# A change to a kernel

A Trainium2 kernel in raw Bass. Each change is traced through the code before it is run; then its result is given, and at the end why.

## The inputs

From the reference program:

~~~python
kernel_name = 'mk_seq_postln_d1_jaxref_r8_4d5402'
~~~

The reference program's inputs, by name, type and shape:

~~~text
L0_attn_x: float32 [16, 512, 128]
L0_attn_Win: float32 [772, 128]
L0_attn_conv_w: float32 [512, 4]
L0_attn_conv_b: float32 [512]
L0_attn_dt_bias: float32 [4]
L0_attn_A_log: float32 [4]
L0_attn_D: float32 [4]
L0_attn_norm_w: float32 [256]
L0_attn_Wout: float32 [128, 256]
L0_ffn_centroids: float32 [8, 128]
L0_ffn_W1: float32 [8, 128, 512]
L0_ffn_b1: float32 [8, 512]
L0_ffn_W2: float32 [8, 512, 128]
L0_ffn_b2: float32 [8, 128]
~~~

## The kernel

This version passes the check below. Parts that the changes do not touch are left out, as marked.

~~~python
from contextlib import ExitStack
import concourse.bass as bass
from concourse import mybir
from concourse.alu_op_type import AluOpType as ALU
F32 = mybir.dt.float32
BF16 = mybir.dt.bfloat16
I32 = mybir.dt.int32
U32 = mybir.dt.uint32
ACT = mybir.ActivationFunctionType
AX_X = mybir.AxisListType.X
P = 128
SEQS, TOKS = 16, 512
NC = TOKS // P
H, HD = 4, 64
DI = H * HD
CC = DI // P
XC = CC + 2
TAPS = 4
E, FF = 8, 512
FB = FF // P
EPS = 1e-5
PADN = 96
TOKENS = SEQS * TOKS
ROW = P + 2
REGION = TOKENS + P
TILES = 2 * TOKENS // P + E
SPARE = E * REGION
LOG_TERMS = (13, 11, 9, 7, 5, 3)
SP_STEPS = 13
# ... lines 30 to 35 stand in the diff
FIN = 4
class Seq:
    def __init__(self, half, off):
        self.half, self.off = half, off
        self.n = 2 * half + off
        self.par = off % 2
        self.use = half + off // 2
    def plus(self, d):
        return Seq(self.half, self.off + d)
def wait(eng, sem, value):
    if not isinstance(value, int) or value > 0:
        eng.wait_ge(sem, value)
def build(nc, t, out):
    ctx = ExitStack()
    with ctx:
        def sb(name, shape, dt=F32):
            return ctx.enter_context(nc.sbuf_tensor(name, shape, dt))
        def bank(name):
            return ctx.enter_context(nc.psum_tensor(name, [P, 512], F32))
        def sem(name):
            return ctx.enter_context(nc.semaphore(name))
# ... lines 57 to 73 left out
        ident = sb("ident", [P, P])
        upto = sb("upto", [P, P])
        after = sb("after", [P, P])
# ... lines 77 to 87 left out
        xT = sb("xT", [P, SEQS, TOKS])
        acc = sb("acc", [P, XC, TOKS])
        xc = [sb(f"xc{i}", [P, XC, TOKS]) for i in range(2)]
        sz = [sb(f"sz{i}", [P, CC, TOKS]) for i in range(2)]
# ... lines 92 to 98 stand in the diff
        Xdt = [sb(f"Xdt{i}", [P, DI]) for i in range(2)]
        Xdd = [sb(f"Xdd{i}", [P, DI]) for i in range(2)]
        Btok = [sb(f"Btok{i}", [P, P]) for i in range(2)]
        state = [sb(f"state{i}", [P, DI]) for i in range(2)]
# ... lines 103 to 134 left out
        pad_at = sb("pad_at", [P, E], I32)
        RING = 8
        xs = [sb(f"xs{i}", [P, ROW]) for i in range(RING)]
# ... lines 138 to 144 stand in the diff
                   for big in (xc[1], sz[1], xD[1], ysq, gt) for k in range(2)]
                + [xc[1][:, k, :].rearrange("p (c d) -> p c d", c=NC) for k in range(2, 4)]
                + [rowB[0][:, :, 0:P], rowB[1][:, :, 0:P]])
        v, ev = (M[0][:, 2 * k:2 * k + 2, :].rearrange("p h s -> p (h s)") for k in range(2))
        sp = ([M[1][:, 2 * k:2 * k + 2, :].rearrange("p h s -> p (h s)") for k in range(2)]
# ... lines 150 to 160 left out
        pl = [bank(f"pl{i}") for i in range(2)]
        p4 = bank("p4")
        p5 = bank("p5")
        p6 = bank("p6")
        p7 = bank("p7")
        w_in = sem("w_in")
        moe_w_in = sem("moe_w_in")
        a_log_in = sem("a_log_in")
        padding_zero = sem("padding_zero")
        const_ready = sem("const_ready")
        const_step = sem("const_step")
        pool_const = sem("pool_const")
        x_in = [sem(f"x_in{i}") for i in range(SEQS)]
# ... lines 174 to 196 stand in the diff
        spare_in = sem("spare_in")
        pads_known = sem("pads_known")
        pads_in = sem("pads_in")
        xs_in = [sem(f"xs_in{i}") for i in range(RING)]
        rows_out = [sem(f"rows_out{i}") for i in range(RING)]
        names_b = ("sT_psum", "w1e_ready", "h_psum", "hT_ready", "ye_psum", "ye_ready")
        biased = sem("biased")
        b2e_ready = sem("b2e_ready")
        (sT_psum, w1e_ready, h_psum, hT_ready, ye_psum, ye_ready) = [sem(n) for n in names_b]
        yy_in = [sem(f"yy_in{i}") for i in range(FIN)]
        fin_out = [sem(f"fin_out{i}") for i in range(FIN)]
        (moe_sum, fin_step, fve_ready, frs_ready, fnb_ready, fout_ready) = [
# ... lines 209 to 215 stand in the diff
            eng.wait_ge(const_ready, CONSTS)
            eng.wait_ge(sem, value)
        block = ctx.enter_context(nc.Block())
        x_seq = t["x"].rearrange("b (c p) d -> b p c d", p=P)
        out_seq = out.rearrange("b (c p) d -> b p c d", p=P)
        moe_seq = moe_rows.rearrange("(k b c p) d -> b p k c d", k=2, b=SEQS, p=P)
        def tokens(ap, n=H):
# ... lines 223 to 238 left out
        def _(dq):
# ... lines 240 to 246 left out
            def slot_dma(s, scan, project, route):
                if project:
                    q = s.plus(1)
                    wait(dq, x1_ready, NC * (q.n - 1))
                    dq.dma_start(xres[q.par][:, :, :], x_seq[q.n]).then_inc(xres_in[q.par], 16)
# ... lines 252 to 291 left out
            for i in range(FIN):
                dq.wait_ge(fin_out[i], 16 * SEQS // FIN)
        @block.tensor
        def _(pe):
            def project_block(q, k):
                if k == 0:
                    wait(pe, sz_ready, CC * (q.n - 1) + 1)
                else:
                    wait(pe, conv_done, XC * q.n + k - 1)
                pe.matmul(pj[k % 2][:, :], w_xbc[:, k * P:(k + 1) * P], xT[:, q.n, :],
                          start=True, stop=True).then_inc(proj_psum, 1)
            def z_block(q, k):
                if k > 0:
                    wait(pe, carried_ready, (NC - 1) * q.n)
                else:
# ... lines 307 to 318 stand in the diff
                wait(pe, xT_ready, q - 1)
                for c in range(NC):
                    mm = pe.transpose((p5, p7)[q % 2][:, c * P:(c + 1) * P], land[q][:, c, :], ident[:, :])
                mm.then_inc(xT_psum, 1)
            def enter_dt(q):
                pe.wait_ge(xT_ready, q + 1)
                o, first = (p6, 0) if q < G0 else (pl[1], G0)
                for c in range(NC):
                    at = ((q - first) * NC + c) * H
                    mm = pe.matmul(o[:, at:at + PADN], xT[:, q, c * P:(c + 1) * P], w_dt[:, :],
                                   start=True, stop=True, skip_group_check=True)
                mm.then_inc(dt_psum, 1)
            def sums(lo, hi, masks, done):
                for k, mask in enumerate(masks):
                    w = (hi - lo) * NC * H
                    mm = pe.matmul(p4[:, k * w:(k + 1) * w], mask[:, :], vals[:, lo:hi, 1, :],
                                   start=True, stop=True, skip_group_check=True)
                mm.then_inc(sums_psum, 1)
            def enter_all():
# ... lines 338 to 341 left out
                pe.wait_ge(const_ready, CONSTS)
# ... lines 343 to 347 left out
                for k in range(2, SEQS):
                    enter_x(k)
                    if k > 2:
                        enter_dt(k - 1)
                    if k == 4:
                        pe.wait_ge(a_ready, 1)
# ... lines 354 to 365 stand in the diff
                pe.wait_ge(xc_ready, XC * (q.n + 1))
                wait(pe, ms_ready, q.n)
                for c in range(NC):
                    tok = slice(c * P, (c + 1) * P)
                    mm = pe.matmul(p7[:, tok], xc[q.par][:, CC, tok], xc[q.par][:, CC + 1, tok],
                                   start=True, stop=True)
                mm.then_inc(G_psum, 1)
            def slot_pe(s, scan, project, route):
                q, r = s.plus(1), s.plus(-1)
                if not scan and project:
                    enter_all()
                    return
                for c in range(NC):
                    tok = slice(c * P, (c + 1) * P)
                    n = NC * s.n + c
# ... lines 381 to 387 stand in the diff
                        if c == 0:
                            wait(pe, x1_ready, NC * s.n)
                        for k in range(CC):
                            mm = pe.transpose(p5[:, k * P:(k + 1) * P], xc[s.par][:, k, tok], ident[:, :])
                        if c + 1 < NC:
                            mm = pe.transpose(p5[:, CC * P:(CC + 1) * P], xc[s.par][:, CC, tok], ident[:, :])
                        mm.then_inc(tr_psum, 1)
                        if c > 0:
                            pe.wait_ge(state_ready, (NC - 1) * s.n + c)
                            pe.matmul(p6[:, 0:DI], xc[s.par][:, CC + 1, tok], state[(c - 1) % 2][:, :],
# ... lines 398 to 403 stand in the diff
                        if c > 0:
                            pe.wait_ge(yv_ready, n)
                        for h in range(H):
                            half = slice((h % 2) * HD, (h % 2 + 1) * HD)
                            mm = pe.matmul(p7[half, (h // 2) * P:(h // 2 + 1) * P],
                                           Xdt[c % 2][:, h * HD:(h + 1) * HD], M[c % 2][:, h, :],
                                           start=(h < 2), stop=(c == 0), skip_group_check=True)
                        if c > 0:
                            pe.wait_ge(carried_ready, (NC - 1) * s.n + c)
                            for k in range(CC):
                                mm = pe.matmul(p7[:, k * P:(k + 1) * P], carried[:, k * P:(k + 1) * P],
                                               ident[:, :], start=False, stop=True, skip_group_check=True)
                        mm.then_inc(y_psum, 1)
                        if c + 1 < NC:
                            pe.wait_ge(Btok_ready, (NC - 1) * s.n + c + 1)
                            pe.wait_ge(Xdd_ready, (NC - 1) * s.n + c + 1)
                            if c == 0:
                                pe.wait_ge(sz_ready, CC * (s.n + 1))
                            pe.matmul(p6[:, DI:2 * DI], Btok[c % 2][:, :], Xdd[c % 2][:, :],
                                      start=True, stop=True).then_inc(state_psum, 1)
# ... lines 424 to 429 stand in the diff
                            mm = pe.transpose(p4[:, k * P:(k + 1) * P], rowA[r.par][:, k, 0:P], ident[:, :])
                        mm.then_inc(uT_psum, 1)
# ... lines 432 to 440 stand in the diff
                        for k in range(NC):
                            mm = pe.matmul(p4[:, k * PADN:(k + 1) * PADN], uT[:, k * P:(k + 1) * P],
                                           w_gate[:, :], start=True, stop=True)
                        mm.then_inc(logit_psum, 1)
                if project:
                    z_block(q, 0)
                if scan:
                    pe.wait_ge(sq_done, NC * (s.n + 1))
                    pe.wait_ge(yv_ready, NC * (s.n + 1))
                    for c in range(NC):
                        for k in range(CC):
                            mm = pe.matmul(p7[:, c * PADN:(c + 1) * PADN], ysq[:, k, c * P:(c + 1) * P],
                                           ones[:, 0:PADN], start=(k == 0), stop=(k == CC - 1))
                    mm.then_inc(ss_psum, 1)
                if scan:
                    pe.wait_ge(g_ready, NC * (s.n + 1))
                    pe.wait_ge(Xdt_ready, NC * (s.n + 1))
                    for c in range(NC):
                        for k in range(CC):
                            mm = pe.matmul(p5[:, c * P:(c + 1) * P], gt[:, k, c * P:(c + 1) * P],
                                           w_out[:, k, :], start=(k == 0), stop=(k == CC - 1))
                    mm.then_inc(out_psum, 1)
                if project:
                    inner_products(q)
                    z_block(q, 1)
                if route:
# ... lines 467 to 470 left out
                    pe.matmul(p4[:, 0:NC * E], before_b[:, :], picked, start=False, stop=True,
                              skip_group_check=True)
                    for k in range(1, NC):
                        mm = pe.matmul(p4[:, (k + 1) * E:(NC + 1) * E], ones_b[:, :], picked[:, 0:(NC - k) * E],
                                       start=False, stop=True, skip_group_check=True)
                    mm.then_inc(rank_psum, 1)
            slots(pe, slot_pe)
            pe.wait_ge(rank_read, SEQS)
            pe.wait_ge(table_ready, 1)
            pe.wait_ge(moe_w_in, 16 * MOE_W_LOADS)
            def transpose_rows(j, k, turn):
                pe.wait_ge(xs_in[k], 16 * (turn + 1))
                pe.transpose(pj[k % 2][:, 0:P], xs[k][:, 0:P], ident[:, :]).then_inc(sT_psum, 1)
            def up(j, k):
                pe.wait_ge(w1e_ready, j + 1)
                for f in range(FB):
                    mm = pe.matmul(pl[k % 2][:, f * P:(f + 1) * P], w1e[k % 2][:, f * P:(f + 1) * P],
                                   sT[k % 2][:, :], start=True, stop=True)
                mm.then_inc(h_psum, 1)
            def expert_of(j):
                return pe.value_load(table[0:1, 1, bass.ds(j, 1)], min_val=0, max_val=E - 1)
            def down(j, k, e):
# ... lines 493 to 495 left out
                for f in range(FB):
                    mm = pe.matmul(o[:, 0:P], hT[k % 2][:, f, :], w2[:, bass.ds(e, 1), f, :].rearrange("p e d -> p (e d)"),
# ... lines 498 to 523 left out
        def _(act):
# ... lines 525 to 532 left out
            def exp_exponents(n, c):
                act.wait_ge(diff_psum, n + 1)
                act.activation(pl[c % 2][:, :], pl[c % 2][:, :], ACT.Exp).then_inc(L_ready, 1)
            def enter_x(q):
                act.wait_ge(xT_psum, q + 1)
                act.copy(xT[:, q, :], (p5, p7)[q % 2][:, :]).then_inc(xT_ready, 1)
            def enter_dt(g, lo, hi):
                w = (hi - lo) * NC * H
                act.wait_ge(v_ready, g + 1)
                act.activation(ev[:, 0:w], v[:, 0:w], ACT.Abs).then_inc(abs_done, 1)
                act.wait_ge(abs_done, g + 1)
                act.activation(ev[:, 0:w], ev[:, 0:w], ACT.Exp, scale=-1.0).then_inc(ev_ready, 1)
            def decay(done, lo, hi, first, last):
                act.wait_ge(sums_psum, done)
                act.activation(vals[:, lo:hi, first:last, :],
                               p4[:, 0:(last - first) * (hi - lo) * NC * H].rearrange(
                                   "p (k n e) -> p n k e", k=last - first, e=NC * H),
                               ACT.Exp).then_inc(decays_ready, 1)
# ... lines 551 to 563 stand in the diff
                act.activation(acc[:, c, :], pj[c % 2][:, :], ACT.Identity, bias=conv_b[:, c:c + 1],
                               scale=conv_w[:, c, TAPS - 1:TAPS]).then_inc(tap0_done, 1)
            def activate(q, k):
                act.wait_ge(conv_done, XC * q.n + k + 1)
                wait(act, y_psum, NC * (q.n - 1))
                act.activation(xc[q.par][:, k, :], acc[:, k, :], ACT.Silu).then_inc(xc_ready, 1)
            def skip_part(q, k):
                act.wait_ge(xc_ready, XC * q.n + k + 1)
# ... lines 572 to 574 left out
            def gate_part(q, k):
                act.wait_ge(z_psum, CC * q.n + k + 1)
                wait(act, g_ready, NC * (q.n - 1))
                act.activation(sz[q.par][:, k, :], (pj[0], p6)[k][:, :], ACT.Silu).then_inc(sz_ready, 1)
            def enter_all():
# ... lines 580 to 582 left out
                enter_x(2)
                enter_dt(0, 0, G0)
                tap0(q, 0)
                tap0(q, 1)
                enter_x(3)
                enter_x(4)
                decay(1, 0, G0, 2, 5)
                set_current(q)
# ... lines 591 to 599 stand in the diff
                enter_x(13)
                activate(q, 2)
                enter_x(14)
                activate(q, 3)
                enter_x(15)
# ... lines 605 to 609 left out
            def square(s, c):
                act.wait_ge(yv_ready, NC * s.n + c + 1)
                wait(act, ss_psum, s.n)
                act.activation(ysq[:, :, c * P:(c + 1) * P], yv[c % 2][:, :, :],
                               ACT.Square).then_inc(sq_done, 1)
            def slot_act(s, scan, project, route):
# ... lines 616 to 619 left out
                for c in range(NC):
# ... lines 621 to 623 left out
                    if scan and c + 1 < NC:
                        act.wait_ge(tr_psum, n + 1)
                        wait(act, state_psum, (NC - 1) * s.n + c - 1)
                        act.copy(Btok[c % 2][:, :], p5[:, CC * P:(CC + 1) * P]).then_inc(Btok_ready, 1)
                    if scan and c == 0:
                        exp_exponents(n + 1, c + 1)
                    if route and c == 1:
                        act.wait_ge(shift_ready, r.n + 1)
                        act.wait_ge(rstd_ready, r.n + 1)
                        act.wait_ge(x1_ready, NC * (r.n + 1))
                        for k in range(NC):
                            act.activation(rowA[r.par][:, k, 0:P], rowA[r.par][:, k, 0:P], ACT.Identity,
                                           bias=shift[:, k:k + 1], scale=rstd[:, k:k + 1]).then_inc(u_ready, 1)
                    if project:
# ... lines 638 to 643 stand in the diff
                        decay(3, G0, SEQS, 4, 5)
                    if scan and c > 0:
                        square(s, c - 1)
                    if route and c == 1:
                        act.wait_ge(u_ready, NC * (r.n + 1))
                        act.wait_ge(uT_psum, r.n + 1)
                        act.copy(uT[:, :], p4[:, :]).then_inc(uT_ready, 1)
                    if route and c == 2:
                        if not (isinstance(r.n, int) and r.n < 2):
                            act.wait_ge(scattered[r.par][1], 16 * NC * r.use)
                        act.copy(rowB[r.par][:, :, 0:P], rowA[r.par][:, :, 0:P]).then_inc(rowB_ready, 1)
                        act.wait_ge(logit_psum, r.n + 1)
# ... lines 656 to 701 left out
        def _(dve):
            def chain(s, base):
                count = [base]
                def link(ins, apart=False):
                    count[0] = count[0] + 1
                    ins.then_inc(s, 1)
                    if apart:
                        wait_apart(dve, s, count[0])
                    else:
                        dve.wait_ge(s, count[0])
                return link
# ... lines 713 to 718 stand in the diff
            dve.wait_ge(w_in, 16 * W_LOADS)
            dve.wait_ge(const_step, 1)
            link(dve.tensor_scalar(neg_a[:, :], neg_a[:, :], -1.0, None, ALU.mult))
            for k in range(CC):
                ins = dve.tensor_scalar(w_out[:, k, :], w_out[:, k, :], norm_w[:, k:k + 1], None, ALU.mult)
            link(ins)
            def tap(q, k, j):
                done = (TAPS - 2) * (XC * q.n + k)
                if j == 1:
                    dve.wait_ge(tap0_done, XC * q.n + k + 1)
                else:
                    dve.wait_ge(tap_done, done + j - 1)
                ins = dve.scalar_tensor_tensor(
                    out=acc[:, k, j:TOKS], in0=pj[k % 2][:, 0:TOKS - j],
                    scalar=conv_w[:, k, TAPS - 1 - j:TAPS - j], in1=acc[:, k, j:TOKS],
                    op0=ALU.mult, op1=ALU.add)
                if j < TAPS - 1:
                    ins.then_inc(tap_done, 1)
                else:
                    ins.then_inc(conv_done, 1)
            def enter_dt(g, lo, hi):
                o = (p6, pl[1])[g]
                seqs, w = hi - lo, (hi - lo) * NC * H
                dve.wait_ge(dt_psum, hi)
                dve.tensor_tensor(tokens(v[:, 0:w]), tokens(o[:, 0:w]),
                                  dt_bias[:, :].unsqueeze(1).broadcast_to([P, seqs * NC, H]),
                                  ALU.add).then_inc(v_ready, 1)
            def softplus(g, lo, hi):
                seqs, w = hi - lo, (hi - lo) * NC * H
                t1, ratio, wsq, pp, mx = (b[:, 0:w] for b in sp)
                link = chain(sp_step, SP_STEPS * g)
                dve.wait_ge(ev_ready, g + 1)
# ... lines 751 to 755 left out
                for term in LOG_TERMS[1:]:
                    link(dve.scalar_tensor_tensor(out=pp, in0=pp, scalar=1.0 / term, in1=wsq,
                                                  op0=ALU.add, op1=ALU.mult))
                link(dve.scalar_tensor_tensor(out=pp, in0=pp, scalar=1.0, in1=ratio, op0=ALU.add,
                                              op1=ALU.mult))
                link(dve.tensor_scalar(mx, v[:, 0:w], 0.0, None, ALU.max))
                link(dve.scalar_tensor_tensor(
                    out=vals[:, lo:hi, 0, :], in0=pp.rearrange("p (n e) -> p n e", n=seqs), scalar=2.0,
                    in1=mx.rearrange("p (n e) -> p n e", n=seqs), op0=ALU.mult, op1=ALU.add))
                for k in range(lo, hi):
# ... lines 766 to 771 stand in the diff
                dve.wait_ge(L_ready, n + 1)
                wait(dve, y_psum, n - 1)
                dve.tensor_tensor(M[c % 2][:, :, :], pl[c % 2][:, :].rearrange("p (h t) -> p h t", h=H),
                                  Gm[:, c, :].unsqueeze(1).broadcast_to([P, H, P]),
                                  ALU.mult).then_inc(M_ready, 1)
            def take_ranks(r):
                dve.wait_ge(rank_psum, r.n + 1)
                dve.tensor_tensor(rows[:, :, :], p4[:, 0:NC * E].rearrange("p (c e) -> p c e", e=E),
                                  next_row[:, :].unsqueeze(1).broadcast_to([P, NC, E]), ALU.add)
                dve.tensor_tensor(gsum[:, :], top[:, :, 0], top[:, :, 1], ALU.add).then_inc(pos_step, 1)
                dve.wait_ge(pos_step, POS_STEPS * r.n + 1)
                dve.tensor_tensor(next_row[:, :], p4[:, NC * E:(NC + 1) * E], next_row[:, :],
                                  ALU.add).then_inc(rank_read, 1)
            def place_rows(r):
                link = chain(pos_step, POS_STEPS * r.n + 1)
                dve.wait_ge(rank_read, r.n + 1)
                dve.wait_ge(rowB_ready, r.n + 1)
# ... lines 789 to 798 left out
                dve.tensor_scalar(token_id[:, :], token_id[:, :], float(TOKS), None,
                                  ALU.add).then_inc(slot_ready, 1)
            def residual(s):
                dve.wait_ge(out_psum, s.n + 1)
                dve.wait_ge(rms_ready, s.n + 1)
                dve.wait_ge(xres_in[s.par], 16 * (s.use + 1))
                if not (isinstance(s.n, int) and s.n < 2):
                    dve.wait_ge(scattered[s.par][0], 16 * NC * s.use)
                for c in range(NC):
                    dve.scalar_tensor_tensor(
                        out=rowA[s.par][:, c, 0:P], in0=p5[:, c * P:(c + 1) * P],
                        scalar=rms[:, c:c + 1], in1=xres[s.par][:, c, :],
                        op0=ALU.mult, op1=ALU.add).then_inc(x1_ready, 1)
            def statistics(s):
# ... lines 813 to 822 left out
                dve.tensor_scalar(ve[:, :], mv[:, :, 1], EPS, None, ALU.add).then_inc(ve_ready, 1)
            def slot_dve(s, scan, project, route):
                q, r = s.plus(1), s.plus(-1)
# ... lines 826 to 832 stand in the diff
                    softplus(1, G0, SEQS)
                    return
                if scan:
                    dve.wait_ge(cur_ready, s.n + 1)
                    dve.wait_ge(G_psum, s.n + 1)
                    dve.tensor_tensor(Gm[:, :, :], p7[:, :].rearrange("p (c k) -> p c k", c=NC),
                                      upto[:, :].unsqueeze(1).broadcast_to([P, NC, P]),
                                      ALU.mult).then_inc(Gm_ready, 1)
                if scan:
                    mask_chunk(s, 0)
                for c in range(NC):
# ... lines 844 to 846 left out
                    if scan:
                        dve.wait_ge(tr_psum, n + 1)
                        if c + 1 < NC:
                            dve.wait_ge(Btok_ready, (NC - 1) * s.n + c + 1)
                        wait(dve, Xdd_ready, (NC - 1) * s.n + max(c - 1, 0))
                        dve.tensor_tensor(heads(Xdt[c % 2][:, :]), heads(p5[:, 0:DI]),
                                          per_head(cur[s.par][:, 0, :], c), ALU.mult).then_inc(Xdt_ready, 1)
                    if route and c == 0:
                        statistics(r)
                    if scan and c > 0:
                        dve.wait_ge(off_psum, (NC - 1) * s.n + c)
                        dve.tensor_tensor(heads(carried[:, :]), heads(p6[:, 0:DI]),
                                          per_head(cur[s.par][:, 2, :], c),
                                          ALU.mult).then_inc(carried_ready, 1)
                    if route and c == 1:
                        dve.wait_ge(rstd_ready, r.n + 1)
                        dve.scalar_tensor_tensor(out=shift[:, :], in0=mv[:, :, 0], scalar=-1.0,
                                                 in1=rstd[:, :], op0=ALU.mult,
# ... lines 865 to 870 stand in the diff
                        tap(q, c - 1, 3)
                    if scan:
                        dve.wait_ge(y_psum, n + 1)
                        dve.wait_ge(xD_ready, CC * (s.n + 1))
                        wait(dve, sq_done, n - 1)
                        wait(dve, g_ready, n - 1)
                        dve.tensor_tensor(yv[c % 2][:, :, :], p7[:, 0:DI].rearrange("p (k d) -> p k d", k=CC),
                                          xD[s.par][:, :, c * P:(c + 1) * P], ALU.add).then_inc(yv_ready, 1)
                    if scan and c + 1 < NC:
                        dve.wait_ge(state_psum, (NC - 1) * s.n + c + 1)
                        if c == 0:
                            dve.tensor_copy(state[0][:, :], p6[:, DI:2 * DI]).then_inc(state_ready, 1)
                        else:
                            dve.wait_ge(decayed_ready, (NC - 2) * s.n + c)
                            dve.tensor_tensor(state[c % 2][:, :], p6[:, DI:2 * DI], decayed[:, :],
                                              ALU.add).then_inc(state_ready, 1)
# ... lines 887 to 894 left out
                if route:
                    dve.wait_ge(eg_ready, r.n + 1)
                    dve.tensor_scalar(eg[:, :, :], eg[:, :, :], 1.0, None, ALU.add).then_inc(gate_step, 1)
# ... lines 898 to 903 left out
                if scan:
                    dve.wait_ge(ss_psum, s.n + 1)
                    wait(dve, rms_ready, s.n)
                    dve.tensor_scalar(ms[:, :], p7[:, 0:NC * PADN].rearrange("p (c e) -> p c e", e=PADN)[:, :, 0],
                                      1.0 / DI, EPS, ALU.mult, ALU.add).then_inc(ms_ready, 1)
                if route:
# ... lines 910 to 913 left out
                    link = chain(gate_step, gate + 4)
# ... lines 915 to 927 left out
            link = chain(table_step, 0)
# ... lines 929 to 941 left out
            expert, start, base, last = (tval[:, k, :] for k in range(4))
# ... lines 943 to 1000 left out
            def minus_mean(turn, i):
                dve.wait_ge(frs_ready, FIN * turn + i + 1)
                dve.scalar_tensor_tensor(out=fnb[i][:, :], in0=fmv[i][:, :, 0], scalar=-1.0,
                                         in1=frs[i][:, :], op0=ALU.mult,
                                         op1=ALU.mult).then_inc(fnb_ready, 1)
            def finish(turn, i, first=False, last=False):
# ... lines 1007 to 1023 left out
                dve.tensor_scalar(fve[i][:, :], fmv[i][:, :, 1], 4 * EPS, None, ALU.add).then_inc(fve_ready, 1)
# ... lines 1025 to 1032 left out
            minus_mean(SEQS // FIN - 1, FIN - 1)
        @block.gpsimd
        def _(pool):
            NCONST = [0]
            def step(ins):
                NCONST[0] += 1
                ins.then_inc(pool_const, 1)
                pool.wait_ge(pool_const, NCONST[0])
# ... lines 1041 to 1046 stand in the diff
            step(pool.memset(after[:, :], 0.0))
            step(pool.affine_select(out=after[:, :], in_=after[:, :], compare_op=ALU.is_ge, fill=1.0,
                                    base=0, pattern=[[1, P]], channel_multiplier=-1))
            step(pool.memset(before_b[:, :], 0.0))
            step(pool.affine_select(out=before_b[:, :], in_=before_b[:, :], compare_op=ALU.is_ge, fill=1.0,
                                    base=0, pattern=[[-1, P]], channel_multiplier=1))
            step(pool.iota(iota8[:, :], pattern=[[1, E]], base=0, channel_multiplier=0,
                           allow_small_or_imprecise_dtypes=True))
            step(pool.iota(iota_tile[:, :], pattern=[[1, TILES]], base=0, channel_multiplier=0,
                           allow_small_or_imprecise_dtypes=True))
            step(pool.iota(token_id[:, :], pattern=[[P, NC]], base=0, channel_multiplier=1,
                           allow_small_or_imprecise_dtypes=True))
            step(pool.iota(region[:, :], pattern=[[REGION, E]], base=0, channel_multiplier=0,
                           allow_small_or_imprecise_dtypes=True))
            step(pool.iota(next_row[:, :], pattern=[[REGION, E]], base=0, channel_multiplier=0,
                           allow_small_or_imprecise_dtypes=True))
# ... lines 1063 to 1073 stand in the diff
                pool.wait_ge(sz_ready, CC * (s.n + 1))
                wait(pool, out_psum, s.n)
                pool.tensor_tensor(gt[:, :, c * P:(c + 1) * P], yv[c % 2][:, :, :],
                                   sz[s.par][:, :, c * P:(c + 1) * P], ALU.mult).then_inc(g_ready, 1)
            def scatter(q, c, k):
                if (c, k) == (0, 0):
                    wait_apart(pool, slot_ready, q.n + 1)
                pool.indirect_dma_start(
                    out=sorted_rows[:, :],
                    out_offset=bass.IndirectOffsetOnAxis(slot[q.par][:, c, k:k + 1], 0),
                    in_=(rowA, rowB)[k][q.par][:, c, :], in_offset=None).then_inc(scattered[q.par][k], 16)
            def decay_state(s, c):
                pool.wait_ge(state_ready, (NC - 1) * s.n + c)
                pool.tensor_tensor(heads(decayed[:, :]), heads(state[(c - 1) % 2][:, :]),
                                   per_head(cur[s.par][:, 4, :], c), ALU.mult).then_inc(decayed_ready, 1)
            def decay_x(s, c):
                pool.wait_ge(Xdt_ready, NC * s.n + c + 1)
                wait(pool, state_psum, (NC - 1) * s.n + c - 1)
                pool.tensor_tensor(heads(Xdd[c % 2][:, :]), heads(Xdt[c % 2][:, :]),
                                   per_head(cur[s.par][:, 3, :], c), ALU.mult).then_inc(Xdd_ready, 1)
            def slot_pool(s, scan, project, route):
# ... lines 1095 to 1105 stand in the diff
                    decay_x(s, 0)
                if route:
                    pool.wait_ge(ve_ready, r.n + 1)
                    pool.tensor_tensor(rstd[:, :], ve[:, :], neg_half[:, :], ALU.pow).then_inc(rstd_ready, 1)
# ... lines 1110 to 1147 stand in the diff
                for c in range(NC):
                    scatter(Seq(0, SEQS - 1), c, k)
            def store(j, k):
# ... lines 1151 to 1158 left out
            def add_experts(turn, i):
# ... lines 1160 to 1162 left out
                pool.tensor_tensor(fin[i][:, 0:ON_POOL], yy[i][:, 0, 0:ON_POOL], yy[i][:, 1, 0:ON_POOL],
                                   ALU.add).then_inc(moe_sum, 1)
# ... lines 1165 to 1213 left out
~~~

## The check

Each version is built for the chip and then run in the instruction-level simulator with its race detector on. The run must end, and the outputs must be finite and agree with the reference within bounds. A version can fail by a data race, a semaphore race, a deadlock, NaN or inf, wrong values, a read of memory that it has not written, or a refusal by the build. The simulator fills memory that was never written with NaN and refuses most reads of bytes that still belong to an earlier tile.

## Change 1, to the kernel above

~~~diff
--- before.py
+++ after.py
@@ -30,6 +30,9 @@
 LN_STEPS = 2
 GATE_STEPS = 6
 G0 = 2
+Q = 32
+KS = 3 * Q
+NH = NC * H
 POS_STEPS = 4
 FIN_STEPS = 3
 ON_POOL = 1
@@ -92,7 +95,15 @@
         xD = [sb(f"xD{i}", [P, CC, TOKS]) for i in range(2)]
         vals = sb("vals", [P, SEQS, 5, NC * H])
         cur = [sb(f"cur{i}", [P, 5, NC * H]) for i in range(2)]
-        lhsA = [sb(f"lhsA{i}", [P, H, P]) for i in range(2)]
+        parts = sb("parts", [P, SEQS, KS], BF16)
+        rest = sb("rest", [P, SEQS, NH])
+        S = [sb(f"S{i}", [KS, P], BF16) for i in range(2)]
+        pick_t = sb("pick_t", [KS, NH, P], BF16)
+        pick_s = sb("pick_s", [KS, NC, H * P], BF16)
+        which = sb("which", [KS, NH])
+        ident_b = sb("ident_b", [P, P], BF16)
+        too_early = sb("too_early", [P, P], BF16)
+        b2e_mem = sb("b2e_mem", [P, 4, P])
         L = [sb(f"L{i}", [P, H, P]) for i in range(2)]
         Gm = sb("Gm", [P, NC, P])
         M = [sb(f"M{i}", [P, H, P]) for i in range(2)]
@@ -138,7 +149,7 @@
         sT = Btok
         w1e = [M[i][:, :, :].rearrange("p h s -> p (h s)") for i in range(2)]
         hT = L
-        b2e = [lhsA[i // 2][:, i % 2, :] for i in range(4)]
+        b2e = [b2e_mem[:, i, :] for i in range(4)]
         ye = [yv[i // 2][:, i % 2, :] for i in range(4)]
         land = ([Gm[:, :, :], uT[:, :].rearrange("p (c d) -> p c d", c=NC)]
                 + [big[:, k, :].rearrange("p (c d) -> p c d", c=NC)
@@ -174,23 +185,23 @@
         xres_in = [sem(f"xres_in{i}") for i in range(2)]
         names_pe = ("xT_psum", "dt_psum", "proj_psum", "z_psum", "sums_psum", "diff_psum", "G_psum",
                     "tr_psum", "off_psum", "y_psum", "state_psum", "ss_psum", "out_psum", "uT_psum",
-                    "logit_psum", "rank_psum")
+                    "logit_psum", "rank_psum", "S_psum")
         (xT_psum, dt_psum, proj_psum, z_psum, sums_psum, diff_psum, G_psum, tr_psum, off_psum, y_psum,
-         state_psum, ss_psum, out_psum, uT_psum, logit_psum, rank_psum) = [sem(n) for n in names_pe]
-        names_act = ("xT_ready", "abs_done", "ev_ready", "L_ready", "tap0_done", "Btok_ready", "sq_done", "cur_ready",
+         state_psum, ss_psum, out_psum, uT_psum, logit_psum, rank_psum, S_psum) = [sem(n) for n in names_pe]
+        names_act = ("xT_ready", "abs_done", "ev_ready", "L_ready", "tap0_done", "Btok_ready", "sq_done", "cur_ready", "S_ready",
                      "uT_ready", "rowB_ready", "eg_ready", "decays_ready", "xc_ready", "sz_ready",
                      "xD_ready")
-        (xT_ready, abs_done, ev_ready, L_ready, tap0_done, Btok_ready, sq_done, cur_ready, uT_ready, rowB_ready,
+        (xT_ready, abs_done, ev_ready, L_ready, tap0_done, Btok_ready, sq_done, cur_ready, S_ready, uT_ready, rowB_ready,
          eg_ready, decays_ready, xc_ready, sz_ready, xD_ready) = [sem(n) for n in names_act]
         names_dve = ("x1_ready", "Gm_ready", "M_ready", "Xdt_ready", "v_ready", "yv_ready", "state_ready",
                      "sp_step", "a_ready", "tap_done", "conv_done", "carried_ready", "ln_step", "ve_ready", "shift_ready",
                      "u_ready", "gate_step", "chosen_ready", "ms_ready", "pos_step", "rank_read",
-                     "slot_ready")
+                     "slot_ready", "parts_ready", "split_step")
         (x1_ready, Gm_ready, M_ready, Xdt_ready, v_ready, yv_ready, state_ready, sp_step, a_ready,
          tap_done, conv_done, carried_ready, ln_step, ve_ready, shift_ready, u_ready, gate_step, chosen_ready,
-         ms_ready, pos_step, rank_read, slot_ready) = [sem(n) for n in names_dve]
-        names_pool = ("lhsA_ready", "Xdd_ready", "decayed_ready", "g_ready", "rms_ready", "rstd_ready")
-        (lhsA_ready, Xdd_ready, decayed_ready, g_ready, rms_ready, rstd_ready) = [sem(n) for n in names_pool]
+         ms_ready, pos_step, rank_read, slot_ready, parts_ready, split_step) = [sem(n) for n in names_dve]
+        names_pool = ("picks_made", "Xdd_ready", "decayed_ready", "g_ready", "rms_ready", "rstd_ready")
+        (picks_made, Xdd_ready, decayed_ready, g_ready, rms_ready, rstd_ready) = [sem(n) for n in names_pool]
         scattered = [[sem(f"scattered_{'AB'[k]}{i}") for k in range(2)] for i in range(2)]
         table_step = sem("table_step")
         table_ready = sem("table_ready")
@@ -209,7 +220,7 @@
             sem(n) for n in ("moe_sum", "fin_step", "fve_ready", "frs_ready", "fnb_ready", "fout_ready")]
         W_LOADS = 11
         MOE_W_LOADS = 3
-        CONSTS = 4
+        CONSTS = 5
         def wait_apart(eng, sem, value):
             if not isinstance(value, int):
                 value = eng.to_reg(value)
@@ -307,12 +318,20 @@
                     pe.wait_ge(conv_done, XC * q.n + 3)
                 pe.matmul((pj[0], p6)[k][:, :], w_z[:, k * P:(k + 1) * P], xT[:, q.n, :],
                           start=True, stop=True).then_inc(z_psum, 1)
-            def exponents(n, c):
-                pe.wait_ge(lhsA_ready, n + 1)
+            def turn_parts(q, o):
+                pe.matmul(o, parts[:, q.n, :], ident_b[:, :], start=True, stop=True).then_inc(S_psum, 1)
+            def exponents(q, c):
+                n = NC * q.n + c
+                if c == 0:
+                    pe.wait_ge(S_ready, q.n + 1)
                 wait(pe, M_ready, n - 1)
+                pe.matmul(pl[c % 2][:, :], ident_b[:, :], too_early[:, :].unsqueeze(1).broadcast_to([P, H, P]),
+                          start=True, stop=False, skip_group_check=True)
+                pe.matmul(pl[c % 2][:, :], S[q.par][:, :], pick_s[:, c, :], start=False, stop=False,
+                          skip_group_check=True)
                 for h in range(H):
-                    mm = pe.matmul(pl[c % 2][:, h * P:(h + 1) * P], lhsA[c % 2][:, h, :], upto[:, :],
-                                   start=True, stop=True)
+                    mm = pe.matmul(pl[c % 2][:, h * P:(h + 1) * P], pick_t[:, c * H + h, :], S[q.par][:, :],
+                                   start=False, stop=True, skip_group_check=True)
                 mm.then_inc(diff_psum, 1)
             def enter_x(q):
                 pe.wait_ge(x_in[q], 16)
@@ -354,12 +373,17 @@
                         sums(0, G0, (upto, after, ones), 1)
                         project_block(q, 2)
                     elif k == 6:
-                        exponents(0, 0)
+                        pe.wait_ge(parts_ready, 1)
+                        pe.wait_ge(v_ready, 1)
+                        turn_parts(q, p6[0:KS, P:2 * P])
                         project_block(q, 3)
+                    elif k == 8:
+                        pe.wait_ge(picks_made, 1)
+                        exponents(q, 0)
                     elif k == 10:
                         z_block(q, 0)
                 enter_dt(SEQS - 1)
-                pe.wait_ge(v_ready, 1)
+                pe.wait_ge(S_ready, 1)
                 z_block(q, 1)
                 inner_products(q)
             def inner_products(q):
@@ -381,7 +405,7 @@
                     if scan and (c + 1 < NC or project):
                         if not route and c == 0:
                             pe.wait_ge(v_ready, 2)
-                        exponents(n + 1, c + 1)
+                        exponents(s if c + 1 < NC else q, (c + 1) % NC)
                     if scan:
                         pe.wait_ge(Xdt_ready, n) if not isinstance(n, int) or n > 0 else None
                         wait(pe, Btok_ready, (NC - 1) * s.n + c)
@@ -398,6 +422,13 @@
                                       start=True, stop=True).then_inc(off_psum, 1)
                     if project:
                         project_block(q, c)
+                    if project and c == 1:
+                        if q.n == G0:
+                            pe.wait_ge(parts_ready, 2)
+                            pe.wait_ge(decays_ready, 3)
+                        if route:
+                            wait(pe, rank_read, r.n)
+                        turn_parts(q, p4[0:KS, 0:P])
                     if scan:
                         pe.wait_ge(M_ready, n + 1)
                         pe.wait_ge(Xdt_ready, n + 1)
@@ -424,6 +455,8 @@
                     if route and c == 1:
                         pe.wait_ge(u_ready, NC * (r.n + 1))
                         wait(pe, rank_read, r.n)
+                        if project:
+                            pe.wait_ge(S_ready, q.n + 1)
                         if isinstance(r.n, int) and r.n == 0:
                             pe.wait_ge(decays_ready, 3)
                         for k in range(NC):
@@ -432,9 +465,12 @@
                     if not route and c == 1:
                         pe.wait_ge(a_ready, 2)
                         pe.wait_ge(decays_ready, 1)
+                        pe.wait_ge(parts_ready, 1)
+                        pe.wait_ge(S_ready, 2)
                         sums(G0, SEQS, (upto, after), 2)
                     if not route and c == 2:
                         pe.wait_ge(decays_ready, 2)
+                        pe.wait_ge(parts_ready, 2)
                         sums(G0, SEQS, (ones,), 3)
                     if route and c == 2:
                         pe.wait_ge(uT_ready, r.n + 1)
@@ -551,13 +587,16 @@
             def set_current(q):
                 wait(act, Xdt_ready, NC * (q.n - 1))
                 wait(act, Xdd_ready, (NC - 1) * (q.n - 1))
-                wait(act, lhsA_ready, NC * (q.n - 1))
                 wait(act, decayed_ready, (NC - 2) * (q.n - 1))
                 wait(act, carried_ready, (NC - 1) * (q.n - 1))
                 if isinstance(q.n, int) and q.n <= G0:
                     act.wait_ge(a_ready, 1 if q.n < G0 else 2)
                     act.wait_ge(decays_ready, 1 if q.n < G0 else 3)
                 act.copy(cur[q.par][:, :, :], vals[:, q.n, :, :]).then_inc(cur_ready, 1)
+            def keep_parts(q, o):
+                act.wait_ge(S_psum, q.n + 1)
+                wait(act, diff_psum, NC * (q.n - 1))
+                act.copy(S[q.par][:, :], o).then_inc(S_ready, 1)
             def tap0(q, c):
                 act.wait_ge(proj_psum, XC * q.n + c + 1)
                 wait(act, xc_ready, XC * (q.n - 1) + c + 1)
@@ -591,9 +630,12 @@
                 enter_x(5)
                 tap0(q, 2)
                 enter_x(6)
+                keep_parts(q, p6[0:KS, P:2 * P])
+                tap0(q, 3)
+                enter_x(7)
+                enter_x(8)
                 exp_exponents(0, 0)
-                tap0(q, 3)
-                for k in range(7, 13):
+                for k in range(9, 13):
                     enter_x(k)
                 activate(q, 0)
                 activate(q, 1)
@@ -638,6 +680,7 @@
                         tap0(q, c)
                     if project and c == 1:
                         set_current(q)
+                        keep_parts(q, p4[0:KS, 0:P])
                     if not route and c == 2:
                         decay(2, G0, SEQS, 2, 4)
                     if not route and c == 3:
@@ -713,6 +756,7 @@
             link = chain(const_step, 1)
             dve.memset(w_dt[:, :], 0.0).then_inc(padding_zero, 1)
             dve.memset(w_gate[:, :], 0.0).then_inc(padding_zero, 1)
+            dve.memset(parts[:, :, :], 0.0).then_inc(const_ready, 1)
             dve.memset(ones[:, :], 1.0).then_inc(const_ready, 1)
             dve.memset(ones_b[:, :], 1.0).then_inc(const_ready, 1)
             dve.memset(neg_half[:, :], -0.5).then_inc(const_ready, 1)
@@ -766,6 +810,16 @@
                     ins = dve.tensor_tensor(tokens(vals[:, k, 1, :]), tokens(vals[:, k, 0, :]),
                                             neg_a[:, :].unsqueeze(1).broadcast_to([P, NC, H]), ALU.mult)
                 ins.then_inc(a_ready, 1)
+            def split(g, lo, hi):
+                sums = p4[:, 0:(hi - lo) * NH].rearrange("p (n e) -> p n e", e=NH)
+                high, mid, low = (parts[:, lo:hi, Q * k:Q * k + NH] for k in range(3))
+                link = chain(split_step, 3 * g)
+                dve.wait_ge(sums_psum, g + 1)
+                dve.wait_ge(decays_ready, g + 1)
+                link(dve.tensor_copy(high, sums))
+                link(dve.tensor_tensor(rest[:, lo:hi, :], sums, high, ALU.subtract))
+                link(dve.tensor_copy(mid, rest[:, lo:hi, :]))
+                dve.tensor_tensor(low, rest[:, lo:hi, :], mid, ALU.subtract).then_inc(parts_ready, 1)
             def mask_chunk(s, c):
                 n = NC * s.n + c
                 dve.wait_ge(Gm_ready, s.n + 1)
@@ -826,7 +880,10 @@
                 if project and not scan:
                     enter_dt(0, 0, G0)
                     softplus(0, 0, G0)
-                    for k in range(XC):
+                    for j in range(1, TAPS):
+                        tap(q, 0, j)
+                    split(0, 0, G0)
+                    for k in range(1, XC):
                         for j in range(1, TAPS):
                             tap(q, k, j)
                     enter_dt(1, G0, SEQS)
@@ -865,6 +922,8 @@
                                                  op1=ALU.mult).then_inc(shift_ready, 1)
                     if scan and c + 1 < NC:
                         mask_chunk(s, c + 1)
+                    if not route and c == 2:
+                        split(1, G0, SEQS)
                     if project and c > 0:
                         tap(q, c - 1, 2)
                     if project and c > 0:
@@ -1041,6 +1100,10 @@
             step(pool.memset(ident[:, :], 0.0))
             step(pool.affine_select(out=ident[:, :], in_=ident[:, :], compare_op=ALU.not_equal, fill=1.0,
                                     base=0, pattern=[[-1, P]], channel_multiplier=1))
+            step(pool.tensor_copy(ident_b[:, :], ident[:, :]))
+            step(pool.memset(too_early[:, :], 0.0))
+            step(pool.affine_select(out=too_early[:, :], in_=too_early[:, :], compare_op=ALU.is_ge,
+                                    fill=-(2.0 ** 100), base=0, pattern=[[1, P]], channel_multiplier=-1))
             step(pool.memset(upto[:, :], 0.0))
             step(pool.affine_select(out=upto[:, :], in_=upto[:, :], compare_op=ALU.is_gt, fill=1.0,
                                     base=0, pattern=[[-1, P]], channel_multiplier=1))
@@ -1063,11 +1126,13 @@
             step(pool.memset(pad_tile[:, :], 0.0))
             pool.iota(pad_tile[:, P:P + 1].bitcast(I32), pattern=[[0, 1]], base=2 * TOKENS,
                       channel_multiplier=1).then_inc(const_ready, 1)
-            def expand(n, c, dA):
-                wait(pool, diff_psum, n - 1)
-                pool.tensor_tensor(lhsA[c % 2][:, :, :], after[:, :].unsqueeze(1).broadcast_to([P, H, P]),
-                                   dA[:, (c % NC) * H:(c % NC + 1) * H].unsqueeze(2).broadcast_to([P, H, P]),
-                                   ALU.mult).then_inc(lhsA_ready, 1)
+            def make_picks():
+                step(pool.tensor_tensor(which[:, :], ident[0:KS, 0:NH], ident[0:KS, Q:Q + NH], ALU.add))
+                step(pool.tensor_tensor(which[:, :], which[:, :], ident[0:KS, 2 * Q:2 * Q + NH], ALU.add))
+                step(pool.tensor_copy(pick_t[:, :, :], which[:, :].unsqueeze(2).broadcast_to([KS, NH, P])))
+                pool.tensor_scalar(pick_s[:, :, :].rearrange("p c x -> p (c x)"),
+                                   pick_t[:, :, :].rearrange("p e x -> p (e x)"), -1.0, 0.0, ALU.mult,
+                                   ALU.add).then_inc(picks_made, 1)
             def gate_y(s, c):
                 n = NC * s.n + c
                 pool.wait_ge(yv_ready, n + 1)
@@ -1095,11 +1160,8 @@
                 q, r = s.plus(1), s.plus(-1)
                 old = s.plus(-2)
                 scatters = not (isinstance(s.n, int) and s.n < 2)
-                n = NC * s.n
                 if project and not scan:
-                    pool.wait_ge(a_ready, 1)
-                    for c in range(3):
-                        expand(c, c, vals[:, 0, 1, :])
+                    make_picks()
                     return
                 if scan:
                     pool.wait_ge(cur_ready, s.n + 1)
@@ -1110,38 +1172,26 @@
                 if scan:
                     decay_state(s, 1)
                     decay_x(s, 1)
-                    expand(n + 3, 3, cur[s.par][:, 1, :])
                     gate_y(s, 0)
+                    decay_state(s, 2)
+                    decay_x(s, 2)
+                    gate_y(s, 1)
                 if scatters:
                     scatter(old, 0, 0)
-                if scan:
-                    decay_state(s, 2)
-                    decay_x(s, 2)
-                if project:
-                    pool.wait_ge(cur_ready, q.n + 1)
-                    expand(n + 4, 4, cur[q.par][:, 1, :])
-                if scan:
-                    gate_y(s, 1)
-                if scatters:
                     scatter(old, 1, 0)
-                    scatter(old, 2, 0)
-                if project:
-                    expand(n + 5, 5, cur[q.par][:, 1, :])
                 if scan:
                     gate_y(s, 2)
                 if scatters:
+                    scatter(old, 2, 0)
                     scatter(old, 3, 0)
-                    scatter(old, 0, 1)
                 if scan:
                     gate_y(s, NC - 1)
                     pool.wait_ge(ms_ready, s.n + 1)
-                    if not (isinstance(s.n, int) and s.n < 1):
+                    if s.n > 0:
                         pool.wait_ge(x1_ready, NC * s.n)
                     pool.tensor_tensor(rms[:, :], ms[:, :], neg_half[:, :], ALU.pow).then_inc(rms_ready, 1)
-                if project:
-                    expand(n + 6, 6, cur[q.par][:, 1, :])
                 if scatters:
-                    for c in range(1, NC):
+                    for c in range(NC):
                         scatter(old, c, 1)
             slots(pool, slot_pool)
             for k in range(2):
~~~

### Trace

1. The hunks in order:
- Constants `Q=32`, `KS=96`, `NH=16`.
- SBUF: `lhsA` removed. Added: `parts`, `rest`, `S[2]`, `pick_t`, `pick_s`, `which`, `ident_b`, `too_early`, `b2e_mem`. `b2e` moves off `lhsA`.
- Semaphores: `S_psum`, `S_ready`, `parts_ready`, `split_step`, `picks_made` in; `lhsA_ready` out. `CONSTS` 4 to 5.
- PE: `turn_parts` (p6 on entry, p4 in slots). `exponents` becomes six bf16 matmuls into `pl`. New waits around p4 and p6.
- ACT: `keep_parts`; `set_current` loses a wait; entry order changes.
- DVE: memset of `parts`, `split`, entry taps reordered.
- Pool: `ident_b`, `too_early`, `make_picks`; `expand` removed; scatters and decays reordered; the guard becomes `s.n > 0`.

2. Arithmetic. `upto` is 1 for p <= j, so p4 columns 0:w hold the inclusive sum cum. The old product, `after`·dA with `upto`, sums dA over s < p <= t, which is cum[t]-cum[s]. In the new form the first matmul gives `too_early[s,t]`, which is 0 for t >= s and -2^100 otherwise. The second gives minus cum[s], the third plus cum[t]. `which[k,e]` is 1 at k = e, 32+e and 64+e, matching `Q*k:Q*k+NH`. Flattened, `pick_s` has e = c*H+h, matching `pick_t[:, c*H+h]`. Three bf16 parts carry about 24 bits. For t < s the exponential is 0 where it was 1, and `Gm` is zero there already. The values agree.

3. Accumulation bits. The first matmul has start=True over 512 columns and 128 partitions. The Trainium skill's PSUM page says this clears the bank's bits on the written quadrants and sets those it writes. The five later ones add. They follow directly in `exponents`, so nothing clears the bits between them.

4. Are zeros present in `parts` columns 16..31 of each group? `dve.memset(parts...)` covers everything and increments `const_ready`. Increments are parts, ones, ones_b, neg_half and the pad iota: 5 = `CONSTS`. PE waits for 5 before `sums`, and `split` waits on `sums_psum`, so the memset is also ordered before the split writes. `ident_b` and `too_early` are Pool steps, each waited, before the iota increment. They sit after the two `ident` steps, so an early wait on `pool_const` for `ident` would not shift.

5. `make_picks`: three stepped instructions, then `tensor_scalar` with `picks_made`. PE waits `picks_made` 1 before its first use. All operands are SBUF, on partitions 0..95. Legal for Pool.

6. Entry, p6. Sequences 0 and 1 put dt up to column 28+96 = 124; `turn_parts` uses 128:256 of the same bank. `v_ready` 1 means DVE has finished its read. ACT reads after `S_psum` 1, and `z_block(q,1)` waits `S_ready` 1. No bank conflict.

7. Can entry deadlock? At k=4 PE issues `sums` and then `project_block(q,2)`, needing `conv_done` 1. DVE now runs `tap(q,0,1..3)` before `split`, which supplies it. `split(0)` needs `sums_psum` 1 and `decays_ready` 1; ACT performs decay before `enter_x(5)`. PE k=6 needs `xT_ready` 6 and `parts_ready` 1. ACT then does `enter_x(6)`, `keep_parts`, and `tap0(q,3)`, whose projection needs `conv_done` 2 from taps after `split`. PE k=8 needs `xT_ready` 8, given by `enter_x(7)`; ACT runs `enter_x(8)` before `exp_exponents(0,0)`. No cycle.

8. Slot 0, p4. PE c=1: `turn_parts(1)`; readers of group 0 are finished through `parts_ready` 1, which itself follows `decays_ready` 1. Sums 2 waits `S_ready` 2. ACT decay(2) reads p4, then `split(1)` waits `decays_ready` 2, so ACT and DVE do not read the bank together. Sums 3 waits `parts_ready` 2. Width is 2*224 = 448 columns. DVE reaches `split(1)` after `mask_chunk(s,3)`, which needs exponents PE issued at the top of c=2. ACT decay(2) needs only `tap0(q,2)` first, whose projection needs `conv_done` XC*q+1, from DVE c=1. No cycle.

9. Slot 1: q=2=G0 waits `parts_ready` 2 and `decays_ready` 3, both produced in slot 0. Middle slot s=5: q=6, r=4; `rank_read` 4 means sequence 3's ranks are read. `uT` transposes wait `S_ready` 7. Does the earlier `rank_read` wait block? Its rank matmul was issued in the previous PE slot. The call site of `take_ranks` is in left-out lines, so its exact place is not shown; no printed line puts it behind PE's c=1 output.

10. `S` reuse: q=6 overwrites `S[0]` last used by q=4; ACT waits `diff_psum` 20, covering sequences 0..4. `exponents(q,0)` waits `S_ready` 7. `pl` reuse waits `M_ready` n-1, so chunk n-2 is read. The final slot has no project, so nothing is left pending.

11. `split` internals: the chain waits after high, rest and mid; counts run 0..3, then 3..6. Only one operand of each instruction is in PSUM. Group slices are disjoint.

12. Pool reorder. `decay_state(s,2)` waits `state_ready` 3s+2, which follows DVE's read of `decayed`. `decay_x(s,2)` waits `Xdt_ready` 4s+3 and `state_psum` 3s+1. DVE's `yv` at c=2 needs `g_ready` 4s+1 from `gate_y(s,0)`, already issued before. At c=3 it needs 4s+2 from `gate_y(s,1)`, before the scatters. All rowA scatters precede the last gate, hence precede `residual(s)`. rowB scatters for s-2 end slot s; ACT's reuse comes in slot s+1. Removing `lhsA_ready` from `set_current` matches the removed reader.

13. `q.n == G0` and `s.n > 0` have lost the integer guard. With a register value the comparison would yield an expression. If it counts as true, the first adds waits already met and the second emits the same `x1_ready` wait as before. If equality counts as false, the slot with q=2 is still covered when it is peeled, as the integer test for r.n == 0 suggests. `slots` is left out; a refusal to convert to bool cannot be shown.

14. Space: added 3072+1024+512+4096+4096+64+256+256+2048 = 15424 bytes, less 4096 for `lhsA`: 11328 net. The total cannot be formed. The printed large buffers (xT 32 KiB, xc 16, acc, sz and xD 8 each) leave room.

15. Weighing. No printed line gives a race, cycle or wrong value. The riskiest new access is p4, shared by sums, parts and uT; `pe.wait_ge(S_ready, q.n + 1)` and `pe.wait_ge(parts_ready, 2)` close it. The remaining doubt is the unguarded comparisons and the unseen place of `take_ranks`. The forecast is a pass.

Verdict before the run: it passes the check (chance of passing: 77 in 100).

### Result

The version passed the check. It also gave the right result on a Trainium2 chip.

## Why change 1 passed

A near version failed with a data race:

~~~text
PsumBankConflict: PSUM bank conflict (core 0): DVE READ(p4) and the earlier Activation READ(p4) both use PSUM bank 4, partitions 0-31, and nothing orders them: the earlier instruction is Activation instruction #17 and engine DVE is only synchronized with Activation instructions through #15.
Prior Instruction I-5292 : ACT Activation wait:S[sums_psum]>=1 out=[dt.float32@vals_set+32:[[1280, 128], [80, 2], [1, 48]]] in=[dt.float32@p4_set:[[512, 128], [16, 2], [32, 3], [1, 16]], 0, 1, 0] func=ActivationFunctionType.Exp  update:S[decays_ready]++1
[cut]
~~~

From that version to this one (the hunks that bear on the fault; 9 others are left out):

~~~diff
--- before.py
+++ after.py
@@ -809,4 +816,5 @@
                 link = chain(split_step, 3 * g)
                 dve.wait_ge(sums_psum, g + 1)
+                dve.wait_ge(decays_ready, g + 1)
                 link(dve.tensor_copy(high, sums))
                 link(dve.tensor_tensor(rest[:, lo:hi, :], sums, high, ALU.subtract))
~~~

The easiest place to break is bank p4 just after `sums`. Two engines read it: ACT in `decay`, which waits only on `sums_psum`, and DVE in `split`, whose `tensor_copy` and first `subtract` both take `sums` from p4. Without a further wait, both become ready on the same PE increment. The added line `dve.wait_ge(decays_ready, g + 1)` makes DVE wait for ACT's completed read: 1 for group 0, 2 for group 1.

The near version's `split` lacked that line. Its message names the ACT `Exp` waiting `sums_psum>=1`, with three groups of 16 columns written from offset 32. That is `decay(1, 0, G0, 2, 5)`. It says DVE was synchronized with Activation only through #15, while this read was #17. The DVE instruction is cut off; it is likely `link(dve.tensor_copy(high, sums))`.

The rule is in the message and in the Trainium skill's PSUM page: two engines may not use one bank and quadrant together, two reads included. That page reports errors and wrong read data on the chip for this pairing.

Later writes to p4 are held too. Slot 0's later `sums` wait on `S_ready` 2 and then `parts_ready` 2, and `turn_parts` for q = 2 waits on `parts_ready` 2 and `decays_ready` 3. Versions without those waits: not run.

The trace in hindsight. The forecast was right. Step 8 decided it: it saw that `decays_ready` 2 keeps ACT and DVE from reading p4 together. Step 7 listed `decays_ready` 1 only as a dependency, though group 0 is where the near version failed.

Step 15 is false in "close it": the two PE waits do not order ACT's read against DVE's; the wait in `split` does. Step 8 is false in "needs only `tap0(q,2)` first": the printed `Btok` copy with its `tr_psum` wait also precedes `decay(2)`, which itself waits on `sums_psum` 2. No cycle follows.

Step 13 is false in saying that `q.n == G0` lost an integer guard: that test is new in this change, and only the `s.n` test had one before. Step 9 rested on the unseen call of `take_ranks`, step 13 on the unseen `slots`, and step 14's "leave room" on an unformed total. The build and the passing run settle these doubts for this version.

To carry over. When a change adds a second engine's read of a PSUM bank that another engine already reads after the same matmul, check for a wait between the two readers; each waiting on the producer is not enough.
